# Issue of the per-group mask and weight-row loads moved from the sync queue to the scalar queue in the edge loop

A Trainium2 kernel in raw Bass, reviewed for correctness before it was run.

## The reference

~~~python
import numpy as np
import jax
import jax.numpy as jnp
def _softmax(x, axis=-1):
    return jax.nn.softmax(x, axis=axis)
def _gelu(x):
    return jax.nn.gelu(x, approximate=True)
def _silu(x):
    return jax.nn.silu(x)
def _sigmoid(x):
    return jax.nn.sigmoid(x)
def _layernorm(x, axis=-1, eps=1e-05):
    m = jnp.mean(x, axis=axis, keepdims=True)
    v = jnp.var(x, axis=axis, keepdims=True)
    return (x - m) / jnp.sqrt(v + eps)
def _scatter_add(tgt, idx, src, axis=0):
    return tgt.at[idx].add(src)
def _segment_sum(src, seg, n):
    return jax.ops.segment_sum(src, seg, n)
kernel_name = 'mk_gnn_resnorm_d2_gnn_r32_619fd0'
def setup_inputs(seed: int=0):
    np.random.seed(seed)
    _w = jnp.asarray
    def _rec_inputs():
        import jax
        import jax.numpy as jnp
        _gk = jax.random.key(seed)
        x = -0.000202 + 1 * jax.random.normal(jax.random.fold_in(_gk, 1), (3125, 128), jnp.float32)
        src = jax.random.randint(jax.random.fold_in(_gk, 2), (100000,), 0, 3125, jnp.int32)
        dst = jax.random.randint(jax.random.fold_in(_gk, 3), (100000,), 0, 3125, jnp.int32)
        _o = jnp.argsort(dst, stable=True)
        src = src[_o]
        dst = dst[_o]
        edge_weight = jax.random.uniform(jax.random.fold_in(_gk, 13), (100000,), jnp.float32, 0.0, 1)
        return (x, src, dst, edge_weight)
    x, src, dst, edge_weight = _rec_inputs()
    def _L0_gnn_setup():
        import jax, jax.numpy as jnp
        import numpy as np
        N_NODES = 50000
        N_EDGES = 25000
        HID = 128
        key = jax.random.key(seed)
        ks = jax.random.split(key, 10)
        s_msg = 1.0 / np.sqrt(2 * HID + 1)
        s_u1 = 1.0 / np.sqrt(2 * HID)
        s_u2 = 1.0 / np.sqrt(HID)
        return {'z': jax.random.normal(ks[0], (N_NODES, HID), dtype=jnp.float32), 'edge_weight': jax.random.uniform(ks[1], (N_EDGES,), dtype=jnp.float32), 'edge_src': jax.random.randint(ks[2], (N_EDGES,), 0, N_NODES), 'edge_dst': jax.random.randint(ks[3], (N_EDGES,), 0, N_NODES), 'Wm': jax.random.normal(ks[4], (2 * HID + 1, HID), dtype=jnp.float32) * s_msg, 'bm': jax.random.normal(ks[5], (HID,), dtype=jnp.float32) * s_msg, 'W1': jax.random.normal(ks[6], (2 * HID, HID), dtype=jnp.float32) * s_u1, 'b1': jax.random.normal(ks[7], (HID,), dtype=jnp.float32) * s_u1, 'W2': jax.random.normal(ks[8], (HID, HID), dtype=jnp.float32) * s_u2, 'b2': jax.random.normal(ks[9], (HID,), dtype=jnp.float32) * s_u2}
    _L0_gnn_all = _L0_gnn_setup()
    _L0_gnn_in = {k: v for k, v in _L0_gnn_all.items() if k in ('Wm', 'bm', 'W1', 'b1', 'W2', 'b2')}
    del _L0_gnn_all
    def _L1_gnn_setup():
        import jax, jax.numpy as jnp
        import numpy as np
        N_NODES = 50000
        N_EDGES = 25000
        IN_CH, HID_CH, OUT_CH = (128, 256, 128)
        def _glorot(key, shape):
            fan_in, fan_out = (shape[1], shape[0])
            lim = float(np.sqrt(6.0 / (fan_in + fan_out)))
            return jax.random.uniform(key, shape, jnp.float32, -lim, lim)
        def _sage_conv(x, src, dst, Wl, bl, Wr, n_nodes):
            msg = x[src]
            agg = jax.ops.segment_sum(msg, dst, num_segments=n_nodes)
            deg = jax.ops.segment_sum(jnp.ones((src.shape[0],), x.dtype), dst, num_segments=n_nodes)
            mean = agg / jnp.maximum(deg, 1.0)[:, None]
            return mean @ Wl.T + bl + x @ Wr.T
        key = jax.random.key(seed)
        ks = jax.random.split(key, 8)
        x = jax.random.normal(ks[0], (N_NODES, IN_CH), jnp.float32)
        edge_index = jax.random.randint(ks[1], (2, N_EDGES), 0, N_NODES, jnp.int64)
        return {'x': x, 'edge_index': edge_index, 'W1l': _glorot(ks[2], (HID_CH, IN_CH)), 'b1l': jnp.zeros((HID_CH,), jnp.float32), 'W1r': _glorot(ks[3], (HID_CH, IN_CH)), 'W2l': _glorot(ks[4], (OUT_CH, HID_CH)), 'b2l': jnp.zeros((OUT_CH,), jnp.float32), 'W2r': _glorot(ks[5], (OUT_CH, HID_CH))}
    _L1_gnn_all = _L1_gnn_setup()
    _L1_gnn_in = {k: v for k, v in _L1_gnn_all.items() if k in ('W1l', 'b1l', 'W1r', 'W2l', 'b2l', 'W2r')}
    del _L1_gnn_all
    return {'x': x, 'src': src, 'dst': dst, 'edge_weight': edge_weight, 'L0_gnn_Wm': _L0_gnn_in['Wm'], 'L0_gnn_bm': _L0_gnn_in['bm'], 'L0_gnn_W1': _L0_gnn_in['W1'], 'L0_gnn_b1': _L0_gnn_in['b1'], 'L0_gnn_W2': _L0_gnn_in['W2'], 'L0_gnn_b2': _L0_gnn_in['b2'], 'L1_gnn_W1l': _L1_gnn_in['W1l'], 'L1_gnn_b1l': _L1_gnn_in['b1l'], 'L1_gnn_W1r': _L1_gnn_in['W1r'], 'L1_gnn_W2l': _L1_gnn_in['W2l'], 'L1_gnn_b2l': _L1_gnn_in['b2l'], 'L1_gnn_W2r': _L1_gnn_in['W2r']}
def reference(x, src, dst, edge_weight, L0_gnn_Wm, L0_gnn_bm, L0_gnn_W1, L0_gnn_b1, L0_gnn_W2, L0_gnn_b2, L1_gnn_W1l, L1_gnn_b1l, L1_gnn_W1r, L1_gnn_W2l, L1_gnn_b2l, L1_gnn_W2r):
    import jax
    import jax.numpy as jnp
    def _L0_gnn_ref(z, edge_weight, edge_src, edge_dst, Wm, bm, W1, b1, W2, b2):
        import jax, jax.numpy as jnp
        import numpy as np
        N_NODES = 50000
        N_EDGES = 25000
        HID = 128
        n, H = z.shape
        Wd, Ws, ww = (Wm[:H], Wm[H:2 * H], Wm[2 * H])
        msgs = z[edge_dst] @ Wd + z[edge_src] @ Ws + edge_weight[:, None] * ww[None, :] + bm
        agg = jax.ops.segment_max(msgs, edge_dst, num_segments=n)
        deg = jax.ops.segment_sum(jnp.ones_like(edge_weight), edge_dst, num_segments=n)
        agg = jnp.where(deg[:, None] > 0, agg, jnp.zeros((), dtype=z.dtype))
        W1a, W1b = (W1[:H], W1[H:])
        hidden = jax.nn.relu(z @ W1a + agg @ W1b + b1)
        return hidden @ W2 + b2
    def _L1_gnn_ref(x, edge_index, W1l, b1l, W1r, W2l, b2l, W2r):
        import jax, jax.numpy as jnp
        import numpy as np
        N_NODES = 50000
        N_EDGES = 25000
        IN_CH, HID_CH, OUT_CH = (128, 256, 128)
        def _glorot(key, shape):
            fan_in, fan_out = (shape[1], shape[0])
            lim = float(np.sqrt(6.0 / (fan_in + fan_out)))
            return jax.random.uniform(key, shape, jnp.float32, -lim, lim)
        def _sage_conv(x, src, dst, Wl, bl, Wr, n_nodes):
            msg = x[src]
            agg = jax.ops.segment_sum(msg, dst, num_segments=n_nodes)
            deg = jax.ops.segment_sum(jnp.ones((src.shape[0],), x.dtype), dst, num_segments=n_nodes)
            mean = agg / jnp.maximum(deg, 1.0)[:, None]
            return mean @ Wl.T + bl + x @ Wr.T
        src, dst = (edge_index[0], edge_index[1])
        n = x.shape[0]
        h = _sage_conv(x, src, dst, W1l, b1l, W1r, n)
        h = jax.nn.relu(h)
        out = _sage_conv(h, src, dst, W2l, b2l, W2r, n)
        return out
    edge_index = jnp.stack([src, dst])
    x = _layernorm(x + _L0_gnn_ref(x, edge_weight, src, dst, L0_gnn_Wm, L0_gnn_bm, L0_gnn_W1, L0_gnn_b1, L0_gnn_W2, L0_gnn_b2), axis=-1)
    x = _layernorm(x + _L1_gnn_ref(x, edge_index, L1_gnn_W1l, L1_gnn_b1l, L1_gnn_W1r, L1_gnn_W2l, L1_gnn_b2l, L1_gnn_W2r), axis=-1)
    return x
_drawn_inputs = setup_inputs
def setup_inputs(seed=0):
    import zlib
    import numpy as np
    out = dict(_drawn_inputs(seed))
    spreads = {'L1_gnn_b1l': (0.0, 0.1), 'L1_gnn_b2l': (0.0, 0.1)}
    factors = {'edge_weight': 8.0}
    for name, (base, spread) in spreads.items():
        noise = np.random.default_rng([zlib.crc32(name.encode()), seed]).standard_normal(out[name].shape)
        drawn = base * np.exp(spread * noise) if base else spread * noise
        out[name] = jnp.asarray(drawn.astype(out[name].dtype))
    for name, factor in factors.items():
        out[name] = (out[name] * factor).astype(out[name].dtype)
    return out
~~~

## The kernel before

This version passed the check below.

Parts that the change does not touch are left out, as marked.

~~~python
import concourse.bass as bass
from concourse import mybir
from contextlib import ExitStack
P = 128
N = 3125
F = 128
HID2 = 256
E = 100000
NT = -(-N // P)
LASTN = N - (NT - 1) * P
SB = 256
NS = -(-E // SB)
LASTE = E - (NS - 1) * SB
NG = -(-NS // 2)
BB = -(-NS // P)
BLAST = NS - (BB - 1) * P
EW = 2 * NG * SB
W = 13
COLS = NT * W
AW = N + W
AWORDS = NT * AW // 2
HR = 4
GR = 4
RAW = 5
MR = 2
WR = 2
RC = 16
XG = 4
NX = -(-NT // XG)
NODST = 4095
BIG = 1.7e38
EPS = 1e-5
SLACK = 32
NBL = -(-N // 512)
LATE = NT - 3
ROWS = 4
LOAD = 8
STEP = -(-P // ROWS)
OWN = tuple(range(STEP + 6, NG - 2, STEP))
MERGED = 22 * P
ORDER = (0, 1, 2, 3, 4, 5, 6)
PAIRS = [(t, min(2, NT - t)) for j in ORDER for t in range(4 * j, min(4 * j + 4, NT), 2)]
PAIR_STARTS = [t for t, m in PAIRS]
SOURCES = [h for t, m in PAIRS for h in range(t, t + m)]
CHUNKS = ((0, 4), (4, 8), (8, 12), (12, 16), (16, 20), (20, 23), (23, NT))
MOST = 18
CR = 8
WIDE = 8
NODES = "a source node, which is below N"
STARTS = "a superbatch's first destination node, which is below N"
def size(t):
    return LASTN if t == NT - 1 else P
def last_group(t):
    return min(NG - 1, 8 * t + 9)
def turn(t):
    return NG if t == NT - 1 else last_group(t)
def span(j):
    return (512 * j, 512 * j + 512) if j < 5 else (2560, MERGED) if j == 5 else (MERGED, N)
# ... lines 59 to 64 left out
def plan():
# ... lines 66 to 78 left out
    for j in range(6):
        made.append((NG - 3 + j, j, 20, LATE, j == 0))
    return made
PIECES = plan()
LOADS = [c for c, p in enumerate(PIECES) if p[4]]
DEGREES = [(32 * p + 61 + i, p, 5 * i, 5 * i + 5) for p in range(4) for i in range(5)]
DEGREES += [(174, 4, 0, 8), (175, 4, 8, 16), (176, 4, 16, NT), (187, 5, 0, NT), (NG + 3, 6, 0, NT)]
DEGREE_SLOTS = [k for k, _, _, h1 in DEGREES if h1 == NT]
DRAIN = ((NG + 2, 0, 4), (NG + 5, 4, 8), (NG + 6, 8, 12), (NG + 8, 12, 18), (NG + 9, 18, LATE))
def landings(g):
    return sum(4 - (i in OWN) for i in range(g % GR, g + 1, GR))
def supers(g):
    return range(2 * g, min(2 * g + 2, NS))
def edges(g):
    return len(supers(g)) * SB
def gnn_kernel(nc, x, src, dst, w, Wm, bm, W1, b1, W2, b2, W1lT, b1l, W1rT, W2lT, b2l, W2rT, out):
    f32, i32, bf16, f16, f32r = mybir.dt.float32, mybir.dt.int32, mybir.dt.bfloat16, mybir.dt.float16, mybir.dt.float32r
    ALU, ACT = mybir.AluOpType, mybir.ActivationFunctionType
    def dram(name, shape, dt=f32):
        return nc.dram_tensor(name, shape, dt, kind="Internal").ap()
# ... lines 99 to 104 left out
    scale_d = dram("scale_d", [1, NT * P])
    mask_d = dram("mask_d", [1, EW + SB], bf16)
    wp_d = dram("wp_d", [9, EW], bf16)
    ww_d = dram("ww_d", [3, F], bf16)
    run_d = dram("run_d", [EW, F])
    ctx = ExitStack()
    with ctx:
        def sb(name, shape, dt=f32):
            return ctx.enter_context(nc.sbuf_tensor(name, shape, dt))
        def sem(name):
            return ctx.enter_context(nc.semaphore(name))
# ... lines 116 to 164 left out
        AREA = 15776
        area_at = -(-nc.sbuf_base // 32) * 32
        area = sb("area", [P, AREA])
        (aggT, xr0, xTt, _, tmp, hT, pt, zr, xr1, edge,
         src_n, lo_n, key_n, key3_n, key2_n, gring, hot_l, hot_d, hot_x, S, St, mask, sel, i_key, i_hi, i_rel, quad, raw_w) = carve(
            area,
            (f32, AW), (f32, F), (f32, P), (bf16, P), (f32, P), (f32, P), (bf16, 3, F), (f32, 2, P), (f32, P), (bf16, WR, 512),
            (i32, 2, NS), (f32, 2, NS), (f32, 2, NS), (bf16, 2, 2 * NG), (bf16, NS + 1),
            (f32, GR * 4, F),
            (bf16, HR, 2, P), (bf16, HR, 2, COLS), (bf16, HR, NT + 1),
            (f32, 2, 512), (f32, 512), (bf16, MR, 512), (f32, 2, 2, 2, W),
            (f16, COLS + 1), (bf16, NT + 1), (bf16, W + 1), (bf16, 4, 3 * F), (f32, 1024))
        raw_l = raw_w.rearrange("p (a b) -> p a b", b=512)
# ... lines 178 to 180 left out
        def raw(g):
            return aggT[:, 512 * g:512 * g + 512] if g < 3 else raw_l[:, g - 3, :]
        wp9 = edge[0:9]
        d0_r = edge[64:65].bitcast(i32).rearrange("p a b -> p (a b)")
        own_r = edge[96:97].bitcast(i32)
# ... lines 186 to 196 left out
        G_AT = AW + 5 * F + 512 + 2 * HID2
        RING_AT = G_AT + NT * 3 * F // 2
# ... lines 199 to 236 left out
        bank = [ctx.enter_context(nc.psum_tensor(f"bank{i}", [P, 512], f32)) for i in range(8)]
# ... lines 238 to 254 left out
        landed = [sem(f"landed{i}") for i in range(GR)]
        l_mask = [sem(f"l_mask{i}") for i in range(MR)]
        l_wp = [sem(f"l_wp{i}") for i in range(WR)]
        l_quad, piece_ps, acc_sb = [sem(f"l_quad{i}") for i in range(2)], sem("piece_ps"), sem("acc_sb")
        t_ps, scanned, sT_ps, st_sb = sem("t_ps"), sem("scanned"), sem("sT_ps"), sem("st_sb")
        made, picked, ae_ps, ae_sb = sem("made"), sem("picked"), sem("ae_ps"), sem("ae_sb")
        l_xr, xr_ps, xr_sb = [sem(f"l_xr{i}") for i in range(2)], sem("xr_ps"), sem("xr_sb")
# ... lines 262 to 282 left out
        IN, LANDED = 96, 32
        PE_RUN, ACT_RUN, DVE_RUN = 2 * NS, NS, 3 * NS + 1
        PE_TILE, ACT_TILE, DVE_TILE = (5, 3, 0), (4, 2, 1), (7, 2, 5)
        DVE_COUNT = 3 * NS + 5
# ... lines 287 to 301 left out
        def slots(k, off):
            return k - off if 0 <= k - off < NG else None
        def tiles(k, off, late=0):
            return [t for t in range(NT) if turn(t) + off + (late if t >= NT - 2 else 0) == k]
        def last_tile(k, off, late):
            return [t for t in range(NT) if turn(t) + off + (late if t == NT - 1 else 0) == k]
        SLOTS = NG + 5 + 17
# ... lines 309 to 311 left out
            return len([i for i in range(u) if caster(i) == who])
        def pairs_of(i):
            return [n for n, (t, m) in enumerate(PAIRS) if i >= 0 and t // 4 == ORDER[i]]
        def pieces(k, off=0):
            return [(c, *p) for c, p in enumerate(PIECES) if p[0] + off == k]
        def width(j):
            return min(512, N - 512 * j)
        def transfers(j):
            return sum(len(parts_of(i)) for i in range(j % 2, j + 1, 2))
        LAST = len(CHUNKS)
        @block.sync
        def _(sp):
            sp.dma_start(ws[:, :], Wm[F:2 * F, :]).then_inc(l_ws, 16)
            for i in range(3):
                sp.dma_start(xin[:, 8 * i:8 * i + 8, :], tiled(x, 8 * i, 8)).then_inc(l_x[i], 16)
            sp.dma_start(xin[0:LASTN, NT - 1, :], x[(NT - 1) * P:N, :]).then_inc(l_x[3], 16)
            sp.dma_start(ww_row[0:1, :], Wm[2 * F:2 * F + 1, :]).then_inc(l_ww, 16)
            for tile, table in ((wd[:, :], Wm[0:F, :]), (w1a[:, :], W1[0:F, :]), (w1b[:, :], W1[F:2 * F, :]), (w2[:, :], W2),
                                (w1r[:, :], W1rT), (bm_c, bm.rearrange("(p o) -> p o", o=1)),
                                (b1_c, b1.rearrange("(p o) -> p o", o=1)), (b1l_c[:, 0:1], b1l[0:P].rearrange("(p o) -> p o", o=1)),
                                (b1l_c[:, 1:2], b1l[P:HID2].rearrange("(p o) -> p o", o=1)),
                                (b2_c[:, :], b2.rearrange("(o f) -> o f", o=1).broadcast_to([P, F]))):
                sp.dma_start(tile, table).then_inc(l_par, 16)
            def store_rows(j):
                t, m = XG * j, min(XG, NT - XG * j)
                sp.wait_ge(zs_sb, j + 1)
                if size(t) == P:
                    sp.dma_start(tiled(zs_d, t, m), zs_s[:, t:t + m, :]).then_inc(zs_st, 16)
                else:
                    sp.dma_start(zs_d[t * P:N, :], zs_s[0:LASTN, t, :]).then_inc(zs_st, 16)
            def store_weights(c, stored):
                n = BLAST if c == BB - 1 else P
                for j in range(3):
                    sp.dma_start(wp_d[3 * j:3 * j + 3, c * P * SB:(c * P + n) * SB].rearrange("i (q e) -> q i e", e=SB),
                                 wp_s[0:n, :, c, :]).then_inc(stored, 16)
            sp.wait_ge(mask_ready, 1)
            sp.dma_start(mask_d[0:1, 0:1], none_s[0:1, 0:1]).then_inc(mask_st, 16)
            for c in range(BB):
                n = BLAST if c == BB - 1 else P
                sp.dma_start(mask_d[0, 1 + c * P * SB:1 + (c * P + n) * SB].rearrange("(q e) -> q e", e=SB),
                             mask_s[0:n, c, :]).then_inc(mask_st, 16)
            store_rows(0)
            store_rows(1)
            sp.wait_ge(ww_ready, 1)
            sp.dma_start(ww_d.rearrange("a f -> (a f)").rearrange("(o n) -> o n", o=1),
                         ww_p[0:1, :, :].rearrange("p a f -> p (a f)")).then_inc(ww_stored, 16)
            store_rows(2)
            store_rows(3)
            sp.wait_ge(w_ready0, 1)
            store_weights(0, wp_st0)
            store_rows(4)
            sp.wait_ge(ww_stored, 16)
            for j in range(3):
                sp.dma_start(ww9[3 * j:3 * j + 3, :], ww_d[j:j + 1, :].broadcast_to([3, F])).then_inc(l_ww, 16)
            store_rows(5)
            store_rows(6)
            def load_edges(g):
                n, i = edges(g), g % MR
                if g >= MR:
                    sp.wait_ge(scanned, g - MR + 1)
                sp.dma_start(mask[:, i, 0:n], mask_d[0:1, 512 * g:512 * g + n].broadcast_to([P, n])).then_inc(l_mask[i], 16)
                if g >= WR:
                    sp.wait_ge(t_ps, g - WR + 1)
                sp.dma_start(wp9[:, g % WR, 0:n], wp_d[:, 512 * g:512 * g + n]).then_inc(l_wp[g % WR], 16)
            sp.wait_ge(mask_st, 16 * (BB + 1))
            sp.wait_ge(wp_st0, 48)
            load_edges(0)
            load_edges(1)
            sp.wait_ge(w_ready, 1)
            for c in range(1, BB):
                store_weights(c, wp_st)
            def usual():
                def load_quad(n, stored):
                    _, _, h0, h1, _ = PIECES[LOADS[n]]
                    if n >= 2:
                        sp.wait_ge(piece_ps, LOADS[n - 1])
                    sp.wait_ge(x1_st, 32 * stored)
                    sp.dma_start(quads[n % 2][:, 0:h1 - h0, :], tiled(parts_d, h0, h1 - h0)).then_inc(l_quad[n % 2], 16)
                def load_tile(t):
                    if t >= 2:
                        sp.wait_ge(y_sb, t - 1)
                    sp.dma_start(x_rows(t)[0:size(t), :], x[t * P:t * P + size(t), :]).then_inc(l_xr[t % 2], 16)
                def store_scale(j):
                    sp.wait_ge(scale_sb, j + 1)
                    sp.dma_start(scale_d[0:1, span(j)[0]:span(j)[1]], scale_row(j)).then_inc(scale_st, 16)
                def store_x1(t):
                    k = size(t)
                    sp.wait_ge(x1_sb, t + 1)
                    sp.dma_start(x1_d[t * P:t * P + k, :], hid(t)[0:k, :]).then_inc(x1_st, 16)
                    if t < NT - 2:
                        sp.wait_ge(parts_sb, t + 1)
                        sp.dma_start(parts_d[t * P:t * P + k, :], pt[0:k, :, :].rearrange("p a f -> p (a f)")).then_inc(x1_st, 16)
                def store_zr(t):
                    k = size(t)
                    sp.wait_ge(zr_sb, t + 1)
                    sp.dma_start(zr_d.rearrange("(a p) n -> p a n", p=P)[:, :, t * P:t * P + k], zr_of(t)[:, :, 0:k]).then_inc(zr_st, 16)
                nodes = []
                def own_rows(k):
                    for i, g in enumerate(OWN):
                        at = (4 * g + 3) * P
                        if k == g - STEP - 2:
                            if i >= 2:
                                sp.wait_ge(t_ps, OWN[i - 2] + 1)
                            sp.dma_start(own_r[:, i % 2, 0:P], src[at:at + P].rearrange("(o e) -> o e", o=1)).then_inc(l_own_r, 16)
                        for r in range(max(0, (k - g + STEP) * ROWS), min(P, (k - g + STEP + 1) * ROWS)):
                            if r == 0:
                                sp.wait_ge(l_own_r, 16 * (i + 1))
                            if r % LOAD == 0:
                                nodes[:] = nc.values_load_multi_w_load_instructions(
                                    own_r[:, i % 2, r:r + LOAD], engines=[mybir.EngineType.SP], min_val=0, max_val=N - 1,
                                    skip_runtime_bounds_check_because=NODES)[1]
                            sp.dma_start(own[r:r + 1, i % 2, :], zs_d[bass.ds(nodes[r % LOAD], 1), :]).then_inc(l_own[i % 2], 16)
                sp.wait_ge(wp_st, 48 * (BB - 1))
                sp.wait_ge(zs_st, 16 * NX)
                for k in range(NG + 5):
                    if 2 <= k < NG:
                        load_edges(k)
                    own_rows(k)
                    for t in tiles(k, 0):
                        load_tile(t)
                    for t in tiles(k, 12):
                        store_x1(t)
                    for t in tiles(k, 16):
                        store_zr(t)
                    if k - 2 in DEGREE_SLOTS:
                        store_scale(DEGREE_SLOTS.index(k - 2))
                    for n, c in enumerate(LOADS):
                        if PIECES[c][0] - 1 == k:
                            load_quad(n, len([t for t in range(NT) if turn(t) + 12 <= k]))
                sp.wait_ge(made, NS)
                sp.wait_ge(picked, NG)
                sp.wait_ge(t_ps, NG)
                sp.wait_ge(x1_st, 32 * 20)
                for i, (a, b) in enumerate(((0, 8), (8, 16), (16, 20))):
                    sp.dma_start(gparts[:, a:b, :], tiled(parts_d, a, b - a)).then_inc(l_parts[i], 16)
                sp.wait_ge(ae_ps, NS)
                sp.wait_ge(ae_sb, NS)
                sp.wait_ge(x1_st, 32 * (NT - 2))
                sp.dma_start(late[:, 0:NT - 22, :], tiled(parts_d, 20, NT - 22)).then_inc(l_parts[2], 16)
                store_zr(NT - 3)
                sp.wait_ge(scale_st, 16 * 6)
                for tile, table in ((w1l[:, :], W1lT), (w2_0[:, 0:F], W2lT[0:P, :]), (w2_0[:, F:2 * F], W2rT[0:P, :]),
                                    (w2_1[:, 0:F], W2lT[P:2 * P, :]), (w2_1[:, F:2 * F], W2rT[P:2 * P, :])):
                    sp.dma_start(tile, table).then_inc(l_tail, 16)
                def load_scale(i):
                    j = ORDER[i]
                    if i >= 2:
                        sp.wait_ge(mean_sb, i - 1)
                    if j >= 5:
                        sp.wait_ge(scale_st, 16 * NBL)
                    sp.dma_start(scT[i % 2][:, 0:width(j)],
                                 scale_d[0:1, 512 * j:512 * j + width(j)].broadcast_to([P, width(j)])).then_inc(l_sc[i % 2], 16)
                def load_zr(i):
                    j = ORDER[i]
                    if i:
                        sp.wait_ge(h1_pre, i)
                    sp.dma_start(zrT[:, :, 0:width(j)],
                                 zr_d.rearrange("(a p) n -> p a n", p=P)[:, :, 512 * j:512 * j + width(j)]).then_inc(l_zr, 16)
                def rows_of(table, n):
                    t, m = PAIRS[n]
                    return tiled(table, t, m) if size(t) == P else table[t * P:N, :].unsqueeze(1)
                def load_x1(n):
                    t, m = PAIRS[n]
                    if n >= 4:
                        sp.wait_ge(r_st[n % 2], 16 * ((n - 4) // 2 + 1))
                    sp.dma_start(x1g(n)[0:size(t), 0:m, :], rows_of(x1_d, n)).then_inc(l_x1[n % 4], 16)
                def store_r(n):
                    t, m = PAIRS[n]
                    sp.wait_ge(r_sb, n + 1)
                    sp.dma_start(rows_of(r_d, n), x1g(n)[0:size(t), 0:m, :]).then_inc(r_st[n % 2], 16)
                sp.wait_ge(piece_ps, len(PIECES))
                load_scale(0)
                sp.wait_ge(zr_st, 16 * (NT - 3))
                load_zr(0)
# ... lines 486 to 494 left out
                for n in range(4):
                    load_x1(n)
                sp.dma_start(b2b[:, :], b2l.rearrange("(o f) -> o f", o=1).broadcast_to([P, F])).then_inc(l_b2, 16)
                for j in range(NBL + 1):
                    if j + 2 < NBL:
# ... lines 500 to 509 left out
                def load_scales(j):
                    a, b = columns(j)
                    if j >= 2:
                        sp.wait_ge(scaled, j - 1)
                    sp.dma_start(scT[j % 2][:, 0:b - a], scale_d[0:1, a:b].broadcast_to([P, b - a])).then_inc(l_s2[j % 2], 16)
                def load_rx(j):
                    if j >= 2:
# ... lines 517 to 537 left out
            def general():
# ... lines 539 to 544 left out
                for i in range(2):
                    sp.wait_ge(l_mask[i], 16)
                    sp.wait_ge(l_wp[i], 16)
                for tile, table in ((q_wd[:, :], Wm[0:F, :]), (q_w1l[:, :], W1lT), (q_w2l[:, :, :], W2lT.rearrange("(a p) f -> p a f", p=P)),
                                    (q_w2r[:, :, :], W2rT.rearrange("(a p) f -> p a f", p=P)),
# ... lines 550 to 552 left out
                def run(q, i, last=False):
# ... lines 554 to 558 left out
                    else:
                        sp.dma_start(q_idx[:, :].unsqueeze(2), src[at].rearrange("(u p o) -> p u o", p=P, o=1),
                                     allow_slow_non_contiguous=True).then_inc(q_in[q], 16)
                    sp.dma_start(q_mask[:, :], mask_d[0:1, at].broadcast_to([P, SB])).then_inc(q_in[q], 16)
                    for j in range(3):
                        sp.dma_start(q_wp[3 * j:3 * j + 3, :], wp_d[3 * j:3 * j + 3, at]).then_inc(q_in[q], 16)
                    sp.wait_ge(q_act, i + (act_at(q) + 1))
                    sp.dma_start(run_d[at, :].rearrange("(u p) f -> p u f", p=P), q_out[:, :, :]).then_inc(q_in[q], 16)
# ... lines 567 to 575 left out
                runs(0)
                sp.dma_start(q_dst_i[:, :], dst[0:SB].rearrange("(o e) -> o e", o=1).broadcast_to([P, SB])).then_inc(q_counted, 16)
                with sp.Fori(1, NS - 1) as i:
                    sp.wait_ge(q_dve, i * 3 + (dve_at(0) + DVE_RUN - 2))
                    sp.dma_start(q_dst_i[:, :], dst[bass.ds(i * SB, SB)].rearrange("(o e) -> o e", o=1).broadcast_to([P, SB])).then_inc(q_counted, 16)
                sp.wait_ge(q_dve, (NS - 1) * 3 + dve_at(0) + DVE_RUN - 2)
                sp.dma_start(q_dst_i[:, 0:LASTE], dst[(NS - 1) * SB:E].rearrange("(o e) -> o e", o=1).broadcast_to([P, LASTE])).then_inc(q_counted, 16)
                for t in range(NT):
                    k = size(t)
# ... lines 585 to 607 left out
        def _(act):
# ... lines 609 to 631 left out
                a, b = 512 * j, min(512 * j + 512, N)
                act.wait_ge(x_T, j + 1)
                nc.scalar.copy(xT[:, a:b], bank[2 + j % 2][:, 0:b - a]).then_inc(x_sb, 1)
            copy_xT(0)
            copy_xT(1)
            act.wait_ge(l_w, 48)
            nc.scalar.copy(wp_s[:, 0, 0, :], w_s[:, 0, :]).then_inc(w_high, 1)
            nc.scalar.copy(wp_s[:, 0, 1:BB, :], w_s[:, 1:BB, :]).then_inc(w_high, 1)
            copy_xT(2)
            copy_xT(3)
            act.wait_ge(w_rest, 1)
            nc.scalar.copy(wp_s[:, 1, 0, :], res[:, 0, :]).then_inc(w_mid, 1)
            copy_xT(4)
            act.wait_ge(w_rest, 2)
            nc.scalar.copy(wp_s[:, 1, 1:BB, :], res[:, 1:BB, :]).then_inc(w_mid, 1)
            copy_xT(5)
            copy_xT(6)
            def copy_raw(g):
                act.wait_ge(raw_ps, g + 1)
                nc.scalar.copy(raw(g), L_BANK[:, :]).then_inc(raw_sb, 1)
            copy_raw(0)
            for n, (u, tile) in enumerate(((0, lo_n), (1, lo_n), (0, key_n), (1, key_n), (0, key3_n), (1, key3_n))):
                if n == 4:
                    copy_raw(1)
                act.wait_ge(nat_T, n + 1)
                nc.scalar.copy(tile[:, u, 0:NS], bank[(6, 7, 0, 1)[n % 4]][:, 0:NS]).then_inc(nat_sb, 1)
            act.wait_ge(nat_T, 7)
            nc.scalar.copy(key2_n[:, 0:NS], bank[0][:, 0:NS]).then_inc(nat_sb, 1)
            copy_raw(2)
            act.wait_ge(wd_T, 1)
            nc.scalar.copy(wdT[:, :], bank[5][:, 0:P]).then_inc(wd_sb, 1)
            copy_raw(3)
            act.wait_ge(l_starts, 32)
            act.wait_ge(zs_st, 16 * NX)
            act.wait_ge(wp_st0, 48)
            act.wait_ge(wp_st, 48 * (BB - 1))
            act.wait_ge(mask_st, 16 * (BB + 1))
            act.wait_ge(large_ready, 1)
            act.wait_ge(wc_sb, 1)
            def usual():
                starts = []
                def adjacent(g):
                    for s in supers(g):
                        if s % RC == 0:
                            starts[:] = nc.values_load_multi_w_load_instructions(
                                d0_r[:, s:min(s + RC, NS)], engines=[mybir.EngineType.Activation], min_val=0, max_val=N - 1,
                                skip_runtime_bounds_check_because=STARTS)[1]
                        at = starts[s % RC]
                        act.wait_ge(ae_ps, s + 1)
                        if s:
                            act.wait_ge(ae_sb, s)
                        nc.scalar.copy(adj[:, :, bass.ds(at, W)], A_BANK[s % 2][:, 0:COLS].rearrange("p (h w) -> p h w", w=W))
                        nc.scalar.copy(aggT[:, bass.ds(at, W)], A_BANK[s % 2][:, 384:384 + W]).then_inc(ae_sb, 1)
                def messages(g):
                    n = edges(g)
                    act.wait_ge(sT_ps, g + 1)
                    nc.scalar.copy(St[:, 0:n], S_BANK[:, 0:n]).then_inc(st_sb, 1)
                def copy_xr(t):
                    act.wait_ge(xr_ps, t + 1)
                    if t:
                        act.wait_ge(v_ps, t)
                    nc.scalar.copy(xTt[:, 0:size(t)], M1[:, P:P + size(t)]).then_inc(xr_sb, 1)
                def root(t):
                    act.wait_ge(var_sb, t + 1)
                    nc.scalar.activation(sd[0:size(t), 0:1], mv[0:size(t), 0, 1:2], ACT.Sqrt, bias=eps[0:size(t), :]).then_inc(sd_sb, 1)
                def copy_x1T(t):
                    act.wait_ge(x1_T, t + 1)
                    if 0 < t < NT - 1:
                        act.wait_ge(zr_st, 16 * t)
                    nc.scalar.copy(zr_of(t)[:, 0, 0:size(t)], M0[:, 384:384 + size(t)]).then_inc(x1T_sb, 1)
                def copy_zr(t):
                    act.wait_ge(zr_ps, t + 1)
                    for a in range(2):
                        last = nc.scalar.activation(zr_of(t)[:, a, 0:size(t)], M1[:, (2 + a) * P:(2 + a) * P + size(t)], ACT.Identity, bias=b1l_c[:, a:a + 1])
                    last.then_inc(zr_sb, 1)
                for k in range(SLOTS):
                    if k == 3:
                        copy_raw(4)
                    if slots(k, 2) is not None:
                        adjacent(k - 2)
                    if slots(k, 1) is not None:
                        messages(k - 1)
                    for t in tiles(k, 13, -1):
                        copy_zr(t)
                    for t in tiles(k, 10):
                        copy_x1T(t)
                    for t in tiles(k, 7):
                        root(t)
                    for t in last_tile(k, 2, 1):
                        copy_xr(t)
                def relu(i):
                    j = ORDER[i]
                    act.wait_ge(h1_pre, i + 1)
                    nc.scalar.activation(hB[:, i % 2, :, 0:width(j)], hB[:, i % 2, :, 0:width(j)], ACT.Relu).then_inc(h1_sb, 1)
                def split(n):
                    t, m = PAIRS[n]
                    k = size(t)
                    act.wait_ge(gr_ps, n + 1)
                    nc.scalar.copy(g_pair(n)[:, :, 0, :], bank[5 + n % 3][0:k, 0:m * HID2].rearrange("p (t f) -> p t f", f=HID2)[:, :, 0:F]).then_inc(g_high, 1)
                def cast(u):
                    j, i = divmod(u, NT)
                    a, b = columns(j)
                    if u >= CR:
                        act.wait_ge(l2_step, u - CR + 1)
                    else:
                        act.wait_ge(gr_ps, len(PAIRS))
                    nc.scalar.copy(counts[0:size(SOURCES[i]), u % CR, 0:b - a], adj[0:size(SOURCES[i]), SOURCES[i], a:b]).then_inc(cast_act, 1)
                def roots_of(j):
                    act.wait_ge(z_var, j + 1)
                    for t, m, k in parts_of(j):
                        o = t - CHUNKS[j][0]
                        last = nc.scalar.activation(sd2[0:k, j % 2, o:o + m], mv2[0:k, j % 2, o:o + m, 1], ACT.Sqrt, bias=eps[0:k, :])
                    last.then_inc(z_sd, 1)
                for j in range(NBL + 1):
                    if j < NBL:
                        relu(j)
                    for n in pairs_of(j - 1):
                        split(n)
                for u in range(LAST * NT):
                    if caster(u) == "act":
                        cast(u)
                    if u > NT and u % NT == 20:
                        roots_of(u // NT - 1)
                roots_of(LAST - 1)
            def general():
                def run(q, i):
                    act.wait_ge(q_pe, i * 2 + (pe_at(q) + 2))
                    nc.scalar.copy(q_out[:, :, :], bank[1][:, 0:SB].rearrange("p (u f) -> p u f", f=F)).then_inc(q_act, 1)
                def runs(q):
                    run(q, 0)
                    with act.Fori(1, NS - 1) as i:
                        act.wait_ge(q_in[q], i * IN)
                        run(q, i)
                    act.wait_ge(q_in[q], IN * (NS - 1))
                    run(q, NS - 1)
                runs(0)
                for t in range(NT):
                    k, at = size(t), pe_at(0) + PE_RUN + 5 * t
                    act.wait_ge(q_pe, at + 1)
                    nc.scalar.copy(q_xT[:, 0:k], bank[0][:, 0:k]).then_inc(q_act, 1)
# ... lines 772 to 794 left out
        def _(pool):
# ... lines 796 to 801 left out
            def gathers(g):
# ... lines 803 to 806 left out
                elif g >= GR:
                    pool.wait_ge(t_ps, g - GR + 1)
                for s in supers(g):
                    for u in range(1 if g in OWN and s % 2 else 2):
# ... lines 811 to 815 left out
            def usual():
                for g in range(RAW, NG):
                    gathers(g)
                def cast(u):
# ... lines 820 to 864 left out
        def _(dve):
# ... lines 866 to 917 left out
            rows_out(1)
            link(nc.vector.tensor_tensor(rel[:, :, :], dst_f[:, :, :], first.broadcast_to([P, BB, SB]), ALU.subtract))
            rows_out(2)
            dve.wait_ge(w_mid, 1)
# ... lines 922 to 931 left out
            rows_out(6)
            link(nc.vector.tensor_tensor(key2_f[:, :, :], dst_f[:, :, P:SB], after.broadcast_to([P, BB, P]), ALU.is_equal))
            nc.vector.scalar_tensor_tensor(key2_f[:, :, :], hi_f[:, :, P:SB], 1.0, key2_f[:, :, :], ALU.add, ALU.mult).then_inc(rows_ready[3], 1)
            middle = dst_f[:, :, P - 1:P]
# ... lines 936 to 952 left out
            def usual():
# ... lines 954 to 962 left out
                def pick(g):
                    if g >= 2:
                        dve.wait_ge(ae_ps, 2 * (g - 1))
                    lasts = key3_n[:, :, 2 * g:2 * g + 2].unsqueeze(3).broadcast_to([P, 2, 2, W])
                    near = i_rel[:, 0:W].unsqueeze(1).unsqueeze(1).broadcast_to([P, 2, 2, W])
                    nc.vector.tensor_tensor(sel[:, g % 2, :, :, :], near, lasts, ALU.is_equal).then_inc(picked, 1)
                def scan(g):
                    n = edges(g)
                    dve.wait_ge(t_ps, g + 1)
                    dve.wait_ge(l_mask[g % MR], 16 * (g // MR + 1))
                    if g:
                        dve.wait_ge(scanned, g)
                    nc.vector.tensor_tensor_scan(S[:, g % 2, 0:n], mask[:, g % MR, 0:n], T_BANK[g % 2][:, 0:n],
                                                 S[:, (g + 1) % 2, 511:512] if g else 0.0, ALU.min, ALU.max).then_inc(scanned, 1)
                def add_piece(c, j, first):
                    a, b = span(j)
# ... lines 979 to 1030 left out
                for k in range(SLOTS):
                    if k < NG:
                        scan(k)
                    for c, s, j, h0, h1, _ in pieces(k, 1) + pieces(k):
# ... lines 1035 to 1049 left out
                    if k - 1 in DEGREE_SLOTS[:6]:
                        scale_from(DEGREE_SLOTS.index(k - 1))
                    if k == NG + 10:
                        add_piece(len(PIECES), 6, True)
                        degree_row(6)
# ... lines 1055 to 1100 left out
                def with_bias(j):
                    dve.wait_ge(l_b2, 16)
                    dve.wait_ge(l_rx[j % 2], 16 * transfers(j))
                    for t, m, k in parts_of(j):
                        r = rx(j)[0:k, t - CHUNKS[j][0]:t - CHUNKS[j][0] + m, :]
                        link(nc.vector.tensor_tensor(r, r, b2b[0:k, :].unsqueeze(1).broadcast_to([k, m, F]), ALU.add))
                def scale(j):
                    a, b = columns(j)
# ... lines 1109 to 1255 left out
        def _(pe):
# ... lines 1257 to 1301 left out
            def rows_T(g):
                n, o = edges(g), T_BANK[g % 2]
                pe.wait_ge(l_wp[g % WR], 16 * (g // WR + 1))
                nc.tensor.matmul(o[:, 0:n], ww9[0:9, :], wp9[:, g % WR, 0:n], start=True, stop=False)
                if g < RAW:
                    pe.wait_ge(raw_sb, g + 1)
                    last = nc.tensor.matmul(o[:, 0:n], ws[:, :], raw(g), start=False, stop=True)
                else:
                    pe.wait_ge(landed[g % GR], 16 * (landings(g) - 4 + n // P))
                    for b in range(n // P):
# ... lines 1312 to 1316 left out
                        last = nc.tensor.matmul(o[:, b * P:(b + 1) * P], rows, ident[:, :],
                                                start=False, stop=b == n // P - 1, is_transpose=True)
                last.then_inc(t_ps, 1)
            raw_T(0)
            pe.wait_ge(rows_ready[0], 1)
# ... lines 1322 to 1348 left out
            def usual():
                def products(g):
                    n = edges(g)
                    pe.wait_ge(scanned, g + 1)
                    for b in range(n // P):
                        last = nc.tensor.transpose(S_BANK[:, b * P:(b + 1) * P], S[:, g % 2, b * P:(b + 1) * P], ident[:, :])
                    last.then_inc(sT_ps, 1)
                def adjacent(g):
# ... lines 1357 to 1368 left out
                    for s in supers(g):
                        o = A_BANK[s % 2]
                        for u in range(2):
                            b = s % 2 * 2 + u
                            last = nc.tensor.matmul(o[:, 384:384 + WIDE * W].rearrange("p (n w) -> p n w", w=W), St[:, b * P:(b + 1) * P],
                                                    sel[:, g % 2, u, s % 2, :].unsqueeze(1).broadcast_to([P, WIDE, W]),
                                                    start=u == 0, stop=u == 1)
                        last.then_inc(ae_ps, 1)
# ... lines 1377 to 1459 left out
                for k in range(SLOTS):
# ... lines 1461 to 1467 left out
                    if k == 3:
                        raw_T(4)
                    if 2 <= k < NG:
                        rows_T(k)
                    if slots(k, 2) is not None:
# ... lines 1473 to 1488 left out
                    for at, h0, h1 in DRAIN:
                        if at == k:
                            if h0 == 0:
                                pe.wait_ge(ae_sb, NS)
                                pe.wait_ge(scanned, NG)
                            drain_piece(h0, h1)
                    if k == NG + 10:
                        for n in (1, 2):
                            layer1(n, LATE, NT - 1)
                    if k == NG + 11:
                        pe.wait_ge(acc_sb, len(PIECES) + 1)
                        layer1(0, LATE, NT - 1)
# ... lines 1501 to 1613 left out
_INS = ["x", "src", "dst", "edge_weight", "L0_gnn_Wm", "L0_gnn_bm", "L0_gnn_W1", "L0_gnn_b1", "L0_gnn_W2", "L0_gnn_b2",
        "L1_gnn_W1l", "L1_gnn_b1l", "L1_gnn_W1r", "L1_gnn_W2l", "L1_gnn_b2l", "L1_gnn_W2r"]
_TRANSPOSED = ["L1_gnn_W1l", "L1_gnn_W1r", "L1_gnn_W2l", "L1_gnn_W2r"]
def kernel(**inputs):
# ... lines 1618 to 1623 left out
    for name in _INS:
# ... lines 1625 to 1627 left out
        args.append(nc.dram_tensor(f"in_{name}_dram", a.shape, _mybir.dt.from_np(a.dtype), kind="ExternalInput").ap())
    args.append(nc.dram_tensor("out_0_dram", (N, F), _mybir.dt.float32, kind="ExternalOutput").ap())
# ... lines 1630 to 1633 left out
~~~

## The change

The change takes the steady-state `load_edges` calls off the SP queue, which also carries the single-row `own` loads and the tile traffic, and issues them from ACT. Groups 0 and 1 are still loaded by SP before the branch. ACT then loads group k + 1 at step k, just after `messages(k - 1)`, when the `scanned` and `t_ps` values it needs should already have been reached. Mask and weight rows should then no longer queue behind SP's other work.

~~~diff
--- before.py
+++ after.py
@@ -365,15 +365,11 @@
                 sp.dma_start(ww9[3 * j:3 * j + 3, :], ww_d[j:j + 1, :].broadcast_to([3, F])).then_inc(l_ww, 16)
             store_rows(5)
             store_rows(6)
             def load_edges(g):
-                n, i = edges(g), g % MR
-                if g >= MR:
-                    sp.wait_ge(scanned, g - MR + 1)
-                sp.dma_start(mask[:, i, 0:n], mask_d[0:1, 512 * g:512 * g + n].broadcast_to([P, n])).then_inc(l_mask[i], 16)
-                if g >= WR:
-                    sp.wait_ge(t_ps, g - WR + 1)
-                sp.dma_start(wp9[:, g % WR, 0:n], wp_d[:, 512 * g:512 * g + n]).then_inc(l_wp[g % WR], 16)
+                n = edges(g)
+                sp.dma_start(mask[:, g, 0:n], mask_d[0:1, 512 * g:512 * g + n].broadcast_to([P, n])).then_inc(l_mask[g], 16)
+                sp.dma_start(wp9[:, g, 0:n], wp_d[:, 512 * g:512 * g + n]).then_inc(l_wp[g], 16)
             sp.wait_ge(mask_st, 16 * (BB + 1))
             sp.wait_ge(wp_st0, 48)
             load_edges(0)
             load_edges(1)
@@ -423,10 +419,8 @@
                             sp.dma_start(own[r:r + 1, i % 2, :], zs_d[bass.ds(nodes[r % LOAD], 1), :]).then_inc(l_own[i % 2], 16)
                 sp.wait_ge(wp_st, 48 * (BB - 1))
                 sp.wait_ge(zs_st, 16 * NX)
                 for k in range(NG + 5):
-                    if 2 <= k < NG:
-                        load_edges(k)
                     own_rows(k)
                     for t in tiles(k, 0):
                         load_tile(t)
                     for t in tiles(k, 12):
@@ -685,8 +679,14 @@
                 def messages(g):
                     n = edges(g)
                     act.wait_ge(sT_ps, g + 1)
                     nc.scalar.copy(St[:, 0:n], S_BANK[:, 0:n]).then_inc(st_sb, 1)
+                def load_edges(g):
+                    n, i = edges(g), g % MR
+                    act.wait_ge(scanned, g - MR + 1)
+                    act.dma_start(mask[:, i, 0:n], mask_d[0:1, 512 * g:512 * g + n].broadcast_to([P, n])).then_inc(l_mask[i], 16)
+                    act.wait_ge(t_ps, g - WR + 1)
+                    act.dma_start(wp9[:, g % WR, 0:n], wp_d[:, 512 * g:512 * g + n]).then_inc(l_wp[g % WR], 16)
                 def copy_xr(t):
                     act.wait_ge(xr_ps, t + 1)
                     if t:
                         act.wait_ge(v_ps, t)
@@ -710,8 +710,10 @@
                     if slots(k, 2) is not None:
                         adjacent(k - 2)
                     if slots(k, 1) is not None:
                         messages(k - 1)
+                    if 2 <= k + 1 < NG:
+                        load_edges(k + 1)
                     for t in tiles(k, 13, -1):
                         copy_zr(t)
                     for t in tiles(k, 10):
                         copy_x1T(t)
~~~

## The check

The check is the build for the chip, then a run in the instruction-level simulator with its race detector on. The run must end, and the outputs must be finite and agree with the reference within bounds. The ways it can end:

A. it passes
B. a data race: two accesses to the same memory (SBUF, PSUM or DRAM) that nothing orders, a PSUM bank conflict among them
C. a semaphore race: a wait that different increments can meet, or an increment or clear that is not ordered with a wait and can change what the wait sees
D. deadlock or hang: instructions wait on each other for ever, whether the build finds the cycle, the simulator stops, or the run times out
E. NaN or inf turns up in an output or on the way
F. wrong values: finite, but they differ from the reference by more than the check allows
G. a read of memory that was never written or still holds another tile's data, or an access out of bounds
H. the build refuses the kernel: no space, an operand or instruction that the hardware rules do not allow, or a check of the builder such as low-precision accumulation
I. the chip stops the program with an error

## The review, before the run

**Moved loads: destinations.** ACT at step k loads g = k + 1 into slot g % 2. It waits `scanned >= g - 1`, so scan(g-2) has finished with that `mask` slot. It waits `t_ps >= g - 1`, so rows_T(g-2) has finished with that `wp9` slot. Steps 1 to 194 issue g = 2 to 195, and SP issues 0 and 1, so each group is loaded once. The last group has n = 256 and ends at column 100096 = NS * SB, which is in bounds.

**Moved loads: sources.** ACT passes `mask_st` 80, `wp_st0` 48 and `wp_st` 144 before `usual()`. All of `mask_d` and `wp_d` has therefore landed. Safe.

**Semaphores.** `l_mask[0]` gets 16 from SP (g = 0) and 16 from ACT (g = 2). The second is issued only after scan(0), which waited for the first. `l_wp` is ordered the same way through rows_T. The totals still match `16 * (g // MR + 1)` and `16 * (g // WR + 1)`.

**T_BANK reuse.** No wait on `scanned` is visible in rows_T. It can inherit `scanned >= g - 1` from the `l_wp` wait, because the loader waits on `scanned` first. That survives on ACT.

**Deadlock.** rows_T(k) now needs ACT step k-1 through messages(k-2), hence products(k-2) and adjacent(k-3) on PE. With the offsets shown these belong to PE step k-1, ahead of rows_T(k). ACT's `zr_st` wait at turn(t)+10 needs SP step turn(t-1)+16, normally two steps earlier. No cycle is visible, though part of the PE loop is hidden.

**What SP loses.** Before the change, each SP iteration with 2 <= k < NG began with `scanned >= k - 1` and `t_ps >= k - 1`. These also paced everything after them in program order. Now SP enters the loop after only `wp_st` and `zs_st`. Its first wait on loop compute is `x1_sb` at k = 21 (turn(0) + 12). The work it can run early is:
- k = 4: the `own_r` load into partition 96 of `edge`. This is apart from `wp9` (partitions 0 to 8) and `d0_r` (64).
- k = 6 onward: `sp.dma_start(own[r:r + 1, i % 2, :], zs_d[...])`, four rows a step, waiting only for `l_own_r`. The `t_ps` guard exists only for `i >= 2`.
- k = 9 and 17: load_tile(0) and load_tile(1), with no buffer wait.

`x1_sb`, `zr_sb`, `scale_sb`, `y_sb` and `x1_st` guard the later SP work explicitly.

**Least trusted place: the first fill of `own`.** `OWN` starts at STEP + 6 = 38, so its first row is written at k = 6. The old load_edges(6) waited `t_ps >= 5`, which is exactly when rows_T(4) has finished, the last group below `RAW` = 5 to read a `raw(g)` tile. That looks like a chosen start.

The storage fits too. `own` is not in the carve, and `quad` appears there once while `quads[n % 2]` needs two. The carve totals 15775 of 15776 words, and `raw_w` is a flat 1024-word tile viewed as `raw_l` for groups 3 and 4. A second quad is 4 * 384 bf16 = 768 words and `own` is 2 * 128 = 256 words, together 1024. The hidden lines after `raw_l` very likely place both on `raw_w`.

If so, SP can write `own` while ACT has yet to run copy_raw(4) at its step 3 and PE has yet to read raw(3) or raw(4). `l_own_r`, `zs_st` and `wp_st` order neither. The Trainium skill's DMA page says that the completion semaphore is the ordering an author has, and no wait on `t_ps` or `raw_sb` remains on this path. The second quad stays safe through `x1_st`.

**Numerics, dtypes, shapes.** The transfers are the same, without a cast, and ACT may issue plain DMAs. Nothing here suggests a build refusal.

The overlap is inferred from hidden lines. If `own` has separate storage, the change probably passes.

Chances: A 19%, B 66%, C 3%, D 5%, E 1%, F 3%, G 2%, H 1%, I 0%.

Forecast: B

## The result

The version failed with a data race.

~~~text
RaceCondition: Single-core race (core 0)
WRITE(area) without proper synchronization with prior op WRITE(area) that updates l_own0 to 16, but this WRITE only waited on l_own0 >= 0. The prior op is SDMA packets on HWDGE queue of SP (qSPDynamicHW) engines 0 (#49 on engine 0).
Prior Instruction I-703 :  SP DMACopy out=[dt.float32@area_set+15519:[[15776, 1], [1, 128]], R64[SP_bcreg0_lo:SP_bcreg0_hi]] in=[dt.float32@zs_d_set:R[SP_tmp_701][[128, 1], [1, 128]], R64[SP_bcreg0_lo:SP_bcreg0_hi]] queue=qSPDynamicHW mode=Copy oob_is_err=True cce_op=AluOpType.bypass single_packet=False ant_dge_precooked=True  update:S[l_own0]+=16
Current Instruction I-6282 : ACT TensorCopy wait:S[raw_ps]>=5 out=[dt.float32@area_set+15263:[[15776, 128], [1, 512]]] in=[dt.float32@bank3_set:[[512, 128], [1, 512]]]  update:S[raw_sb]++1
~~~

## The repair

A later version passed the same check. Against the failing version:

~~~diff
--- before.py
+++ after.py
@@ -400,20 +400,19 @@
                 def store_zr(t):
                     k = size(t)
                     sp.wait_ge(zr_sb, t + 1)
                     sp.dma_start(zr_d.rearrange("(a p) n -> p a n", p=P)[:, :, t * P:t * P + k], zr_of(t)[:, :, 0:k]).then_inc(zr_st, 16)
                 nodes = []
                 def own_rows(k):
                     for i, g in enumerate(OWN):
                         at = (4 * g + 3) * P
                         if k == g - STEP - 2:
-                            if i >= 2:
-                                sp.wait_ge(t_ps, OWN[i - 2] + 1)
+                            sp.wait_ge(t_ps, OWN[i - 2] + 1 if i >= 2 else RAW)
                             sp.dma_start(own_r[:, i % 2, 0:P], src[at:at + P].rearrange("(o e) -> o e", o=1)).then_inc(l_own_r, 16)
                         for r in range(max(0, (k - g + STEP) * ROWS), min(P, (k - g + STEP + 1) * ROWS)):
                             if r == 0:
                                 sp.wait_ge(l_own_r, 16 * (i + 1))
                             if r % LOAD == 0:
                                 nodes[:] = nc.values_load_multi_w_load_instructions(
                                     own_r[:, i % 2, r:r + LOAD], engines=[mybir.EngineType.SP], min_val=0, max_val=N - 1,
                                     skip_runtime_bounds_check_because=NODES)[1]
                             sp.dma_start(own[r:r + 1, i % 2, :], zs_d[bass.ds(nodes[r % LOAD], 1), :]).then_inc(l_own[i % 2], 16)
~~~

## Why

**The shared bytes.** The carve of `area` ends with `(f32, 1024)` for `raw_w`. The entries before it sum to 14751 words, so `raw_w` covers words 14751 to 15774. By `raw(g)`, group 3 has 14751 to 15262 and group 4 has 15263 to 15774.

The ACT instruction in the message writes 512 words from `area_set+15263` on 128 partitions and waits for `raw_ps` to reach 5. That is `copy_raw(4)`, which ACT runs at its step `k == 3`.

The SP instruction writes 128 words on one partition from `area_set+15519`, takes its row from `zs_d` and updates `l_own0`. Since 15519 is below the row length 15776, the partition is 0. It is the write `own[r:r + 1, i % 2, :]` with `i % 2 == 0` and r = 0. It brings `l_own0` to 16, the first increment, so i = 0 and g = `OWN[0]` = 38, at SP step k = 38 - 32 = 6. Slot 0 of `own` therefore lies inside raw(4), as 15519 = 14751 + 768 shows.

**The order that was lost.** Before the change, SP called `load_edges(k)` ahead of `own_rows(k)`. At k = 6 it waited for `t_ps` to reach 6 - 2 + 1 = 5. `rows_T(4)` supplies that count, and PE starts its matmul on raw(4) only after `pe.wait_ge(raw_sb, g + 1)`. Both ACT's write and PE's read of raw(4) were thus over before SP wrote `own`.

The change moved `load_edges` to ACT, and the wait went with it. On SP, the rows of i = 0 up to k = 21 are left with `l_own_r`, `wp_st` and `zs_st`, none of which follows `copy_raw(4)` or `rows_T(4)`. The rows of i = 1 come at k = 38, after the `x1_sb` wait at k = 21. In the failing run the DMA came first and the copy second. The tool notes that the copy waited on `l_own0` only to 0, that is, not at all.

That wording points at the wrong end of the cure. A wait on `l_own0` before the copy would order the two writes, but the copy would then erase the fetched row. The needed order is copy, then matmul, then row load.

**The repair.** The one line that acts is `sp.wait_ge(t_ps, OWN[i - 2] + 1 if i >= 2 else RAW)`.
- For i = 0, SP now waits at k = 4 for `t_ps` to reach 5, before the `own_r` load. The row writes at k = 6 follow in SP's program order, so they inherit the chain `raw_sb`, `rows_T(4)`, `t_ps`.
- For i = 1, the same wait is already met in program order.
- For i >= 2 nothing changes.

This cures the fault. It restores an order over the real write and the real read, and does not merely hide the pair from the checker. The wait sits two steps before the first row write; the `own_r` tile in partition 96 of `edge` does not need it. It adds no visible cycle: the mask and weight loads for groups 2 to 4 now come from ACT, and SP has loaded groups 0 and 1 earlier. The later version passed.

The moved `load_edges` itself is untouched by the repair, so its buffers and counts were not the cause.

**Not settled.** The line that defines `own` is not printed; the addresses show where its slot 0 lies. The failing run stopped at its first report, so it does not show whether PE's read of raw(4) would also have met a row write.

## On a chip

Yes, it can do harm: if the row DMA lands first, the copy overwrites fetched `own` rows that group 38 needs, and if it lands between the copy and the matmul, columns 256 to 383 of raw(4) are partly overwritten before PE reads them. The Trainium skill's overview page says that engines run independently and synchronise only through semaphores, and the code has none on this path. Whether it bites on a given chip run depends on timing and was not run.

## The review in hindsight

The forecast and the place were right. The deciding step was to list what SP lost along with the loads: "These also paced everything after them in program order." From there the review matched the old `t_ps >= 5` at k = 6 with `RAW` = 5, and saw that the first `own` row is written at that same step.

The storage was inferred by counting words: a second quad of 768 plus `own` of 256 fills the 1024 words of `raw_w`. The tool's addresses confirm the `own` half, at 14751 + 768 = 15519. The review also named the ACT instruction that appears in the report, `copy_raw(4)`.

The review marked the overlap as an inference and kept 19% on a pass for that reason, which was fair. No real flaw stands out.

## What to carry to other kernels

When a call is moved from one engine's stream to another, list the waits inside it and ask which later instructions of the old stream relied on them in program order. Pay most heed to the first use of a buffer laid over older storage: a guard written only for later trips, such as `if i >= 2`, may leave the first trips covered by an unrelated wait. A race report gives the two accesses in the order in which they ran, which need not be the order the program needs, so choose the direction of the new wait from the data's use.
